# A change to a kernel

A Trainium2 kernel in Tile. Each change is traced through the code before it is run; then its result is given, and at the end why.

## The inputs

From the reference program:

~~~python
kernel_name = 'mk_gnn_preln_d4_gnn_r8_f17e12'
~~~

The reference program's inputs, by name, type and shape:

~~~text
x: float32 [256, 768]
src: int32 [4352]
dst: int32 [4352]
edge_type_3: int32 [4352]
edge_type_4: int32 [4352]
L0_gnn_query_embs: float32 [8, 64, 768]
L0_gnn_W_rel1: float32 [3, 768, 768]
L0_gnn_W_root1: float32 [768, 768]
L0_gnn_b1: float32 [768]
L0_gnn_W_rel2: float32 [3, 768, 768]
L0_gnn_W_root2: float32 [768, 768]
L0_gnn_b2: float32 [768]
L0_gnn_Wg: float32 [768, 1536]
L0_gnn_bg: float32 [768]
L0_gnn_Wq: float32 [768, 1536]
L0_gnn_bq: float32 [768]
L1_gnn_W1: float32 [4, 768, 768]
L1_gnn_root1: float32 [768, 768]
L1_gnn_b1: float32 [768]
L1_gnn_W2: float32 [4, 768, 768]
L1_gnn_root2: float32 [768, 768]
L1_gnn_b2: float32 [768]
L1_gnn_W3: float32 [4, 768, 768]
L1_gnn_root3: float32 [768, 768]
L1_gnn_b3: float32 [768]
L2_gnn_W1: float32 [768, 256]
L2_gnn_a_src1: float32 [4, 64]
L2_gnn_a_dst1: float32 [4, 64]
L2_gnn_b1: float32 [256]
L2_gnn_W2: float32 [256, 256]
L2_gnn_a_src2: float32 [1, 256]
L2_gnn_a_dst2: float32 [1, 256]
L2_gnn_b2: float32 [256]
L2_gnn_Wm1: float32 [256, 256]
L2_gnn_bm1: float32 [256]
L2_gnn_Wm2: float32 [256, 768]
L2_gnn_bm2: float32 [768]
L3_gnn_W1: float32 [768, 768]
L3_gnn_a_src1: float32 [8, 96]
L3_gnn_a_dst1: float32 [8, 96]
L3_gnn_b1: float32 [768]
L3_gnn_W2: float32 [768, 768]
L3_gnn_a_src2: float32 [1, 768]
L3_gnn_a_dst2: float32 [1, 768]
L3_gnn_b2: float32 [768]
~~~

## The kernel

This version passes the check below. Parts that the changes do not touch are left out, as marked.

~~~python
from collections import deque
from contextlib import ExitStack
import numpy as np
import concourse.bass as bass
import concourse.tile as tile
from concourse import mybir
F32 = mybir.dt.float32
FR = mybir.dt.float32r
BF = mybir.dt.bfloat16
I32 = mybir.dt.int32
AF = mybir.ActivationFunctionType
OP = mybir.AluOpType
AX = mybir.AxisListType
N, D, E = 256, 768, 4352
KC = D // 128
NE = E // 128
CB = 384
BIASES = ["L0_gnn_b1", "L0_gnn_b2", "L0_gnn_bg", "L0_gnn_bq", "L1_gnn_b1", "L1_gnn_b2",
          "L1_gnn_b3", "L2_gnn_bm1", "L2_gnn_bm2"]
MARKS = []
GATE_LAG, GATE_HOLD = 3, 2
GATE_FILL, GATE_OUT, GATE_POOL = (8, 3.1, 1.7), 53, (0,)
def half(mh):
    return slice(mh * 128, mh * 128 + 128)
class Ordered:
    def __init__(self, net, engine):
        self.net, self.engine = net, engine
    def __getattr__(self, name):
        f = getattr(self.engine, name)
        def call(*a, **kw):
            r = f(*a, **kw)
            if self.net.ordered:
                self.net.tc.keep_in_program_order(r)
            return r
        return call
class Engines:
    def __init__(self, net, nc):
        for n in ("tensor", "vector", "scalar", "gpsimd", "sync"):
            setattr(self, n, Ordered(net, getattr(nc, n)))
class Net:
    def __init__(self, ctx, tc, d):
# ... lines 42 to 44 left out
        pool = lambda name, bufs, **kw: ctx.enter_context(tc.tile_pool(name=name, bufs=bufs, **kw))
        self.const = pool("const", 1)
        self.ws = pool("ws", 2)
        self.wp = pool("wp", 4)
# ... lines 49 to 51 left out
        self.ps = pool("ps", 1, space=bass.MemoryType.PSUM)
        self.psv = ctx.enter_context(ExitStack())
        self.stream, self.staged, self.fed = deque(), deque(), deque()
    def mark(self, name):
        MARKS.append((int(self.tc.nc.get_next_instruction_name().split('-')[1]), name))
    def psum(self):
        self.psv.close()
        self.pv = self.psv.enter_context(self.tc.tile_pool(name="psv", bufs=1, space=bass.MemoryType.PSUM))
    def pa(self):
        return self.pv.tile([128, 1024], F32, name="pA", bufs=3)
    def p1(self):
        return self.pv.tile([128, 512], F32, name="pS", bufs=6)
    def pb(self):
        return self.ps.tile([128, 512], F32, name="pB", bufs=2)
    def accs(self, mhs=(0, 1)):
        return {m: [self.p1()[:, :CB] for _ in range(2)] for m in mhs}
    def nat(self, tags=("nh", "nl")):
        return tuple(self.act.tile([128, 2, D], FR, name=n, tag=n) for n in tags)
    def split(self, hi, lo, src, relu=False, eng="av"):
        nc = self.nc
        hf = hi.bitcast(F32)
        if relu:
            nc.scalar.activation(hi, src, AF.Relu)
            nc.vector.scalar_tensor_tensor(lo, src, 0.0, hf, op0=OP.max, op1=OP.subtract)
            return
        if eng[0] == "a":
            nc.scalar.activation(hi, src, AF.Copy)
        else:
            nc.vector.tensor_copy(hi, src)
        (nc.vector if eng[1] == "v" else nc.gpsimd).tensor_tensor(lo, src, hf, OP.subtract)
    def constants(self):
        nc, d, c = self.nc, self.d, self.const
        st = self.act.tile([128, 2 * D], F32, name="h")
        self.ident = c.tile([128, 128], F32, name="ident")
        nc.scalar.dma_start(out=self.ident, in_=d["c_ident"])
        self.red = c.tile([128, 32], F32, name="red")
# ... lines 88 to 94 left out
        self.E = c.tile([96, 512], FR, name="E")
        nc.scalar.activation(self.E, st[:96, :512], AF.Copy)
        self.bsel = c.tile([48, 16], FR, name="bsel")
        nc.vector.tensor_copy(self.bsel, st[:48, 512:528])
        self.identr = c.tile([128, 128], FR, name="identr")
        nc.vector.tensor_copy(self.identr, self.ident)
        self.identb = c.tile([128, 128], BF, name="identb")
        nc.vector.tensor_copy(self.identb, self.ident)
        self.bh = c.tile([48, D], FR, name="bh")
        nc.vector.memset(self.bh.bitcast(F32), 0.0)
        self.split(self.bh[:16], self.bh[32:48], bs)
        self.ones = c.tile([128, 1], F32, name="ones")
        nc.vector.memset(self.ones, 1.0)
    def bias(self, out, name, c0, c1):
        i = BIASES.index(name)
        self.nc.tensor.matmul(out, self.bsel[:, i:i + 1].to_broadcast([48, 128]), self.bh[:, c0:c1],
                              start=True, stop=False)
    def bias_all(self, acc, name):
        for mh in acc:
            for cb in range(2):
                self.bias(acc[mh][cb], name, cb * CB, cb * CB + CB)
    def feed_parts(self, eng="av", parts=1):
        if not self.staged and not self.stream:
            return []
        todo = deque()
        self.fed.append((todo, {}))
        def step(i):
            def f():
                t = self.splitting(todo)
                a = t["a"]
                n = -(-a // parts)
                k = slice(i * n, min(i * n + n, a))
                if k.stop > k.start:
                    self.split(t["h"][:, k], t["l"][:, k], t["st"][:, k], eng=eng)
                if i == parts - 1:
                    self.prefetch()
            return f
        todo.extend(step(i) for i in range(parts))
        return [lambda: todo and todo.popleft()()] * parts
    def splitting(self, todo):
        t = next(t for q, t in self.fed if q is todo)
        if not t:
            self.prefetch()
            st, a, c = self.staged.popleft()
            h, l = (self.wp.tile([128, 2 * D], FR, name=n, tag=n)[:, :a * c].rearrange("p (a c) -> p a c", c=c)
                    for n in ("wh", "wl"))
            t.update(st=st, a=a, h=h, l=l)
        return t
    def feed(self, eng="av", parts=1):
        for f in self.feed_parts(eng, parts):
            f()
    def prefetch(self):
        while self.stream and len(self.staged) < 2:
            ap = self.stream.popleft()
            a, c = ap.shape[1], ap.shape[2]
            st = self.ws.tile([128, 2 * D], F32, name="wst", tag="wst")[:, :a * c].rearrange("p (a c) -> p a c", c=c)
            self.nc.sync.dma_start(out=st, in_=ap)
            self.staged.append((st, a, c))
    def take(self, n=1):
        out = []
        for _ in range(n):
            if not self.fed:
                self.feed()
            todo, t = self.fed[0]
            while todo:
                todo.popleft()()
            self.fed.popleft()
            out.append([(t["h"][:, j], t["l"][:, j]) for j in range(t["a"])])
        return out
# ... lines 164 to 167 left out
        gate = cols("L0_gnn_Wg_t") + cols("L0_gnn_Wq_t") + cols("L0_gnn_Wq_b")
# ... lines 169 to 180 left out
    def dense(self, *a, **kw):
        for _ in self.dense_gen(*a, **kw):
            pass
    def dense_gen(self, acc, th, tl, w, start, stop, mhs=(0, 1), cbs=(0, 1), cw=CB, feed=False):
        nc = self.nc
        for i, g in enumerate(w):
# ... lines 187 to 199 left out
    def tr_tiles(self, kcs=KC, tags=("th", "tl")):
        return tuple(self.act.tile([128, kcs, N], FR, name=n, tag=n) for n in tags)
    def transpose(self, t, nh, nl, kcs=KC, mhs=(0, 1), psum=None):
        nc = self.nc
        th, tl = t
        kg = min(3, kcs)
        for k in range(0, kcs, kg):
            for mh in mhs:
                p = (psum or self.pb)()[:, :kg * 128].rearrange("p (k m) -> p k m", m=128)
                for j in range(kg):
                    fs = half(k + j)
                    self.nc.tensor.matmul(p[:, j], nh[:, mh, fs], self.identr, start=True, stop=False)
                    self.nc.tensor.matmul(p[:, j], nl[:, mh, fs], self.identr, start=False, stop=True)
                self.split(th[:, k:k + kg, half(mh)], tl[:, k:k + kg, half(mh)], p)
        return t
    def evac(self, t, acc, mh):
        for cb in range(2):
            cs = slice(cb * CB, cb * CB + CB)
            self.split(t[0][:, mh, cs], t[1][:, mh, cs], acc[mh][cb], relu=True)
    def layernorm(self, x, out, mh, y):
        nc = self.nc
        nh, nl = out
        st = self.sm.tile([128, 2, 6], F32, name="ln_st")
        for i in range(2):
            nc.vector.bn_stats(st[:, i], x[:, mh, i * CB:i * CB + CB])
        mv = self.sm.tile([128, 2], F32, name="ln_mv")
        nc.vector.bn_aggr(mv, st)
        r = self.sm.tile([128, 3], F32, name="ln_r")
        v, z, t = (r[:, i:i + 1] for i in range(3))
        nc.vector.tensor_scalar(v, mv[:, 1:2], 1e-5, None, op0=OP.add)
        zi = z.bitcast(I32)
        nc.vector.tensor_scalar(zi, v.bitcast(I32), 1, None, op0=OP.arith_shift_right)
        nc.vector.tensor_scalar(zi, zi, -1.0, 1597463007.0, op0=OP.mult, op1=OP.add)
        for _ in range(4):
            nc.vector.scalar_tensor_tensor(t, z, v, z, op0=OP.mult, op1=OP.mult)
            nc.vector.tensor_scalar(t, t, -0.5, 1.5, op0=OP.mult, op1=OP.add)
            nc.vector.tensor_tensor(z, z, t, OP.mult)
        nc.vector.tensor_scalar(y, x[:, mh], mv[:, 0:1], z, op0=OP.subtract, op1=OP.mult)
        self.split(nh[:, mh], nl[:, mh], y, relu=True)
    def edges_load(self):
        nc, d = self.nc, self.d
        e = self.cp.tile([128, 4, NE], I32, name="e_i")
        for i, n in enumerate(("src", "dst", "edge_type_3", "edge_type_4")):
            nc.sync.dma_start(out=e[:, i], in_=d[n].rearrange("(p c) -> p c", c=NE))
        self.ef = self.cp.tile([128, 4, NE], F32, name="e_f")
        nc.vector.tensor_copy(self.ef, e)
        io_i = self.cp.tile([128, N], I32, name="io_i")
        nc.gpsimd.iota(io_i, pattern=[[1, N]], base=0, channel_multiplier=0)
        self.io = self.cp.tile([128, N], BF, name="io")
        nc.vector.tensor_copy(self.io, io_i)
    def edges(self):
        nc = self.nc
        f, io = self.ef, self.io
        w = self.cp.tile([128, 3, NE], F32, name="e_w")
        t = self.cp.tile([128, NE], F32, name="e_t")
# ... lines 255 to 258 left out
        ns = self.cp.tile([128, NE], F32, name="e_ns")
        nc.vector.tensor_scalar(ns, f[:, 0], -1.0, None, op0=OP.mult)
        V, B = [], []
        p = [self.pa() for _ in range(2)]
        for hf in range(2):
            c0, c1 = hf * NE // 2, (hf + 1) * NE // 2
            for c in range(c0, c1):
                os_ = self.cp.tile([128, N], BF, name="oh_s", bufs=2)
                od = self.cp.tile([128, 3, N], BF, name="oh_d", bufs=2)
                if c % 2:
                    ot = self.cp.tile([128, N], BF, name="oh_t", bufs=2)
# ... lines 270 to 276 left out
                for sh in range(2):
                    for i, (o, m) in enumerate(((p[sh][:, :512], od[:, 0:2]), (p[sh][:, 512:768], od[:, 2]))):
                        nc.tensor.matmul(o, os_[:, half(sh)], m, start=c == c0, stop=c == c1 - 1)
            pool = self.cp if hf else self.ck
            v = pool.tile([128, 2, 3, N], F32, name=f"cv{hf}")
            b = pool.tile([128, 2, 3, N], F32, name=f"cb{hf}")
# ... lines 283 to 285 left out
            for sh in range(2):
                vs = v[:, sh].rearrange("p a b -> p (a b)")
                bs = b[:, sh].rearrange("p a b -> p (a b)")
                if hf:
                    nc.vector.tensor_scalar(bs, vs, 1.0 / 4096.0, -0.266, op0=OP.mult, op1=OP.add)
                    nc.vector.tensor_scalar(bs, bs, 12582912.0, None, op0=OP.add)
                    nc.vector.tensor_scalar(bs, bs, 12582912.0, None, op0=OP.subtract)
                else:
                    nc.scalar.activation(bs, vs, AF.Copy, scale=1.0 / 4096.0, bias=-0.266)
                    nc.scalar.activation(bs, bs, AF.Copy, bias=12582912.0)
                    nc.scalar.activation(bs, bs, AF.Copy, bias=-12582912.0)
            V.append(v)
            B.append(b)
        lo, hi = V[0], B[0]
        for sh in range(2):
# ... lines 301 to 304 left out
        self.tot = self.ck.tile([128, 2, N], F32, name="tot")
        tmp = self.cp.tile([128, 2, N], F32, name="c_tmp")
# ... lines 307 to 309 left out
        c32 = self.ck.tile([128, 2, N], F32, name="c32")
# ... lines 311 to 314 left out
    def adj_tiles(self, R):
        return [self.aj.tile([128, 2, R, N], FR, name=n, tag=n) for n in ("ah", "al")]
    def adjacency(self, cs, tmp, per=None):
        nc = self.nc
        R = len(cs)
# ... lines 320 to 327 left out
        inv = self.sm.tile([128, 4 * R], F32, name="inv", bufs=1)
        nc.vector.tensor_scalar(inv[:, ::2], p[:, :4 * R:2], 1.0, None, op0=OP.max)
        nc.vector.reciprocal(inv[:, ::2], inv[:, ::2])
        for r, c in enumerate(cs):
# ... lines 332 to 335 left out
            a = tmp.tile([128, 2, N], F32, name="an")
            nc.vector.tensor_tensor(a, c, p[:, None, :].to_broadcast([128, 2, N]), OP.mult)
            if per is None:
                self.split(ah[:, :, r], al[:, :, r], a)
            else:
                h = tmp.tile([128, 2, N], FR, name="ahr", bufs=2)
                l = tmp.tile([128, 2, N], FR, name="alr", bufs=2)
                self.split(h, l, a)
                per(r, h, l)
        if per is None:
            return ah, al
    def counts_late(self):
        nc = self.nc
        self.a4 = [self.dram.tile([128, 2, 4, N], F32, name=f"a4{i}") for i in range(2)]
        def put(r, ah, al):
            nc.sync.dma_start(out=self.a4[0][:, :, r], in_=ah.bitcast(F32))
            nc.sync.dma_start(out=self.a4[1][:, :, r], in_=al.bitcast(F32))
        self.adjacency(self.c4, self.lt, per=put)
        self.cnt = self.const.tile([128, 2, N], F32, name="cnt")
# ... lines 355 to 359 left out
        nc.scalar.activation(self.cnt, p.rearrange("p (a b) -> p a b", b=N), AF.Copy)
    def adj4(self):
        t = self.adj_tiles(4)
        for a, src in zip(t, self.a4):
            self.nc.gpsimd.dma_start(out=a, in_=src.bitcast(FR))
        return t
    def aggregate(self, nh, nl, adj, Y, R):
        nc = self.nc
        ah, al = adj
        Yh, Yl = Y
        RN = R * N
        for k in range(KC):
            fs = half(k)
            for b0 in range(0, RN, 512):
                b1 = min(b0 + 512, RN)
                o = self.p1()[:, :b1 - b0]
                for sh in range(2):
                    hs = ah[:, sh].rearrange("p r n -> p (r n)")[:, b0:b1]
                    ls = al[:, sh].rearrange("p r n -> p (r n)")[:, b0:b1]
                    nc.tensor.matmul(o, nh[:, sh, fs], hs, start=sh == 0, stop=False)
                    nc.tensor.matmul(o, nh[:, sh, fs], ls, start=False, stop=False)
                    nc.tensor.matmul(o, nl[:, sh, fs], hs, start=False, stop=sh == 1)
                self.split(Yh[:, k, b0:b1], Yl[:, k, b0:b1], o)
    def rgcn(self, x, bias, adj, R, early=(0,), fill=None, tr=("th", "tl"), prev=None):
        Y = (self.yp.tile([128, KC, R * N], FR, name="Yh"), self.yp.tile([128, KC, R * N], FR, name="Yl"))
        t = self.tr_tiles(tags=tr)
        if prev:
            self.join(t, x, *prev)
        else:
            self.transpose(t, *x, mhs=early)
        acc = self.accs(early)
        self.bias_all(acc, bias)
        late = tuple(m for m in (0, 1) if m not in early)
        w = self.take(3)
        self.dense(acc, *t, w, False, False, mhs=early, feed=not late)
        self.aggregate(*x, adj, Y, R)
        if late:
            self.transpose(t, *x, mhs=late)
            a2 = self.accs(late)
            self.bias_all(a2, bias)
            acc.update(a2)
            self.dense(acc, *t, w, False, False, mhs=late, feed=True)
        for r in range(R):
            y = [a[:, :, r * N:(r + 1) * N] for a in Y]
            w = self.take(3)
            if r < R - 1:
                self.dense(acc, *y, w, False, False, feed=True)
            if fill:
                fill(r)
        self.dense(acc, *y, w, False, True, mhs=(0,))
        return acc, self.dense_gen(acc, *y, w, False, True, mhs=(1,))
    def join(self, t, x, acc, rest, feeds=3):
        self.evac(x, acc, 0)
        for _ in range(2):
            next(rest)
        self.transpose(t, *x, mhs=(0,))
        for i in range(3):
            if i < feeds:
                self.feed(self.eng)
            for _ in range(2):
                next(rest, None)
        self.evac(x, acc, 1)
    def queries(self):
        nc, d = self.nc, self.d
        self.T = self.dram.tile([8, 96, 4 * D], F32, name="T_scr")
        qh = self.qp.tile([128, KC, 512], FR, name="qh")
        ql = self.qp.tile([128, KC, 512], FR, name="ql")
        for k in range(0, KC, 2):
            s = self.ws.tile([128, 2 * D], F32, name="wst", tag="wst")[:, :1024].rearrange("p (a c) -> p a c", c=512)
            nc.sync.dma_start(out=s, in_=d["qT"][:, k:k + 2])
            self.split(qh[:, k:k + 2], ql[:, k:k + 2], s, eng="ap")
        for cb in range(3):
            w, = self.take()
            gh = self.qp.tile([128, 8, 4, 32], FR, name="gh", bufs=2)
            gl = self.qp.tile([128, 8, 4, 32], FR, name="gl", bufs=2)
            for t in range(4):
                ts = half(t)
                p = self.pb()[:, :256]
                self.bias(p, "L0_gnn_bg", cb * 256, cb * 256 + 256)
                for kc in range(KC):
                    h, l = w[kc]
                    nc.tensor.matmul(p, qh[:, kc, ts], h, start=False, stop=False)
                    nc.tensor.matmul(p, qh[:, kc, ts], l, start=False, stop=False)
                    nc.tensor.matmul(p, ql[:, kc, ts], h, start=False, stop=kc == KC - 1)
                self.split(gh[:, :, t], gl[:, :, t], p.rearrange("p (a b) -> p a b", b=32))
            for i, g in enumerate((gh, gl)):
                nc.sync.dma_start(out=self.T[:, 64 + i * 16:80 + i * 16, cb * 1024:(cb + 1) * 1024],
                                  in_=g.rearrange("p a t f -> p (a t f)").bitcast(F32))
            self.feed(self.eng)
    def product(self, p, th, tl, mh, w, start):
        nc = self.nc
        for kc in range(KC):
            h, l = w[kc]
            for n, (x, y) in enumerate(((th, h), (th, l), (tl, h))):
                nc.tensor.matmul(p, x[:, kc, half(mh)], y, start=start and kc == 0 and n == 0, stop=kc == KC - 1 and n == 2)
                if kc < KC - 1 or n < 2:
                    yield
    def gate_hg(self, mh, t, w, gp, T, done):
        nc = self.nc
        for c in range(3):
            p = self.pb()[:, :256]
            yield from self.product(p, *t, mh, w[c], True)
            def evac(c=c, p=p):
                hc = gp.tile([128, 256], F32, name="hc", bufs=2)
# ... lines 464 to 466 left out
                if b0 in T:
                    for a in (0, 4):
                        o = [T[b0][i * 32:i * 32 + 32, c * 1024 + a * 128:c * 1024 + (a + 4) * 128].rearrange(
                            "p (a t f) -> p a t f", t=4, f=32) for i in range(2)]
                        self.split(o[0], o[1], v[:32, a:a + 4].to_broadcast([32, 4, 4, 32]))
                    b0 += 1
                v = v.to_broadcast([128, 8, 4, 32])
                if c % 2:
                    g = [self.act.tile([128, 8, 4, 32], FR, name=n, tag=n) for n in ("nh", "nl")]
                else:
                    g = gp.tile([128, 2, 8, 4, 32], FR, name="g", tag="g")
                    g = [g[:, 0], g[:, 1]]
                self.split(g[0], g[1], v, eng="vp")
                for i in range(2):
                    nc.sync.dma_start(out=self.T[b0:mh * 4 + 4, i * 32:i * 32 + 32, c * 1024:(c + 1) * 1024],
                                      in_=g[i][b0 % 4 * 32:].rearrange("p a t f -> p (a t f)").bitcast(F32))
                if mh == 1:
                    done()
            yield evac
    def gate_top(self, at, t, done):
        nc = self.nc
        for c in range(3):
            w, = self.take()
            cs = slice(c * 256, c * 256 + 256)
            for mh in range(2):
                p = self.pb()[:, :256]
                self.bias(p, "L0_gnn_bq", cs.start, cs.stop)
                yield from self.product(p, *t, mh, w, False)
                def evac(p=p, mh=mh, cs=cs):
                    nc.scalar.activation(at[:, mh, cs], p, AF.Copy)
                    if mh == 1:
                        done()
                yield evac
    def gate_out(self, mh, h, at, q, w, gp, outs, resid, psum, done=None):
        nc = self.nc
        ms = half(mh)
        ts = []
        for c in range(4):
            if c < 3:
                p = psum()
                for i in range(2):
                    k = 2 * c + i
                    nc.tensor.matmul(p[:, half(i)], q[0][:, k, ms], self.identr, start=True, stop=False)
                    nc.tensor.matmul(p[:, half(i)], q[1][:, k, ms], self.identr, start=False, stop=True)
                def evac(p=p, c=c):
                    t = gp.tile([128, 256], F32, name="g_t", bufs=2)
                    nc.scalar.activation(t, p[:, :256], AF.Tanh)
                    nc.gpsimd.tensor_tensor(t, t, h[:, mh, c * 256:c * 256 + 256], OP.subtract)
                    ts.append(t)
                yield evac
            if c > 0:
                acc = psum()[:, :256]
                yield from self.product(acc, *q, mh, w[c - 1], True)
                def evac(c=c - 1, acc=acc):
                    cs = slice(c * 256, c * 256 + 256)
                    a = gp.tile([128, 256], F32, name="g_a", bufs=2)
                    nc.vector.tensor_tensor(a, acc, at[:, mh, cs], OP.add)
                    nc.scalar.activation(a, a, AF.Sigmoid)
                    nc.vector.tensor_tensor(a, a, ts[c], OP.mult)
                    nc.vector.tensor_tensor(a, a, h[:, mh, cs], OP.add)
                    if resid is None:
                        self.split(outs[0][:, mh, cs], outs[1][:, mh, cs], a)
                    else:
                        nc.vector.tensor_tensor(resid[:, mh, cs], resid[:, mh, cs], a, OP.add)
                    if done:
                        done(c)
                yield evac
    def gate(self, prev, gp, resid=None, half_done=None):
        nc, d = self.nc, self.d
        acc, rest = prev
        fill, deferred, pieces = [], [], deque()
        T, Q, P, qi, qt, wq, outs = {}, {}, {}, {}, [], [], []
        clock = [0]
        def pump(n):
            while n > 0 and fill:
                e = next(fill[0], self)
                if e is self:
                    fill.pop(0)
                    continue
                n -= 1
                if e:
                    deferred.append(e)
                    break
            return n
        def settle():
            while deferred:
                deferred.pop(0)()
        def load(b, r0=0):
            T[b] = gp.tile([96, 4 * D], FR, name="T", bufs=2)
            nc.gpsimd.dma_start(out=T[b][r0:], in_=self.T[b, r0:].bitcast(FR))
            Q[b] = gp.tile([128, 24, 16], F32, name="Q", bufs=2)
            nc.sync.dma_start(out=Q[b], in_=d["qP"][b])
        def more():
            pieces.extend((clock[0] + GATE_LAG, f) for f in self.feed_parts("vp", 3))
        def reduce(g, l):
            b, cg, lh = g // 4, g // 2 % 2, g % 2
            if g % 4 == 0 and l == 0:
                qi[b] = self.pb()
            Pv = P[g].rearrange("p (c j) l n -> p c j l n", j=4)
            for j in range(4):
                o = qi[b][j * 32:j * 32 + 32, :384].rearrange("p (c l n) -> p c l n", l=2, n=32)[:, cg * 3:cg * 3 + 3]
                nc.tensor.matmul(o, self.red, Pv[:, :, j, l:l + 2], start=g % 4 == 0 and l == 0,
                                 stop=g % 4 == 3 and l == 6, tile_position=(0, j * 32), skip_group_check=True)
            if g % 4 == 3 and l == 6:
                def evac():
                    if not qt:
                        qt.extend(self.tr_tiles(tags=("nh", "nl")))
                    qv = qi[b][:, :384].rearrange("p (c l n) -> p c l n", l=2, n=32)
                    q2 = self.sm.tile([128, KC, 32], F32, name="q2", bufs=2)
                    nc.scalar.activation(q2, qv[:, :, 0], AF.Copy)
                    nc.vector.tensor_tensor(q2, q2, qv[:, :, 1], OP.add)
                    ns = slice(b * 32, b * 32 + 32)
                    self.split(qt[0][:, :, ns], qt[1][:, :, ns], q2)
                deferred.append(evac)
        warm = self.sm.tile([128, 1], F32, name="warm", bufs=1)
        nc.scalar.activation(warm, self.ones, AF.Sigmoid)
        load(0, 64)
        x = self.nat()
        t = self.tr_tiles()
        self.join(t, x, acc, rest, 2)
        h = self.act.tile([128, 2, D], F32, name="h")
        at = gp.tile([128, 2, D], F32, name="at")
        for mh in range(2):
            for cb in range(2):
                nc.scalar.activation(h[:, mh, cb * CB:cb * CB + CB], acc[mh][cb], AF.Relu)
        wg = self.take(3)
        fill += [self.gate_hg(0, t, wg, gp, T, None), self.gate_hg(1, t, wg, gp, {}, more), self.gate_top(at, t, more)]
        more()
        pump(18)
        settle()
        self.transpose(t, *x, mhs=(1,), psum=self.p1)
        pump(18)
        self.psum()
        todo, due, hold = [], 0., 0
        for i in range(96):
            clock[0] = i
            g, s = i // 3, i % 3
            b, cg, lh = g // 4, g // 2 % 2, g % 2
            if s == 0:
                P[g] = gp.tile([128, 12, 8, 32], F32, name="P", tag="P", bufs=3)
            p = self.pa()
            for j in range(4):
                fb = cg * 12 + s * 4 + j
                nc.tensor.matmul(p[:, j * 256:j * 256 + 256], T[b][:, half(fb)],
                                 self.E[:, lh * 256:lh * 256 + 256], start=True, stop=True)
            settle()
            o = P[g][:, s * 4:s * 4 + 4]
            f0 = cg * 12 + s * 4
            qa = Q[b][:, f0:f0 + 4, lh * 8:lh * 8 + 8][:, :, :, None].to_broadcast([128, 4, 8, 32])
            if s in GATE_POOL:
                nc.scalar.activation(o.rearrange("p a l n -> p (a l n)"), p, AF.Sigmoid)
                nc.gpsimd.tensor_tensor(o, o, qa, OP.mult)
            else:
                nc.scalar.activation(p, p, AF.Sigmoid)
                nc.vector.tensor_tensor(o, p.rearrange("p (a l n) -> p a l n", a=4, n=32), qa, OP.mult)
            if i == 5 or i % 12 == 1 and 0 < b < 7:
                load(b + 1)
            if pieces and pieces[0][0] <= i:
                pieces.popleft()[1]()
            if s == 2:
                todo += [(g, l) for l in (0, 2, 4, 6)]
            n = 2
            while todo and (n and i >= 3 * todo[0][0] + 2 + GATE_LAG and i >= hold):
                g2, l2 = todo.pop(0)
                reduce(g2, l2)
                n -= 1
                if g2 % 4 == 3 and l2 == 6:
                    hold = i + GATE_HOLD
            if i == GATE_OUT:
                if resid is None:
                    outs.extend(self.nat(("th", "tl")))
                wq += self.take(3)
                fill.append(self.gate_out(0, h, at, qt, wq, gp, outs, resid, self.pb))
            due = min(due + (GATE_FILL[0] if i < 5 else GATE_FILL[1] if i < GATE_OUT else GATE_FILL[2]), 9)
            if due >= 1 and i < 95:
                n = int(due)
                due -= n - pump(n)
        settle()
        for a in todo:
            reduce(*a)
        settle()
        while fill:
            pump(10 ** 6)
            settle()
        self.psum()
        if half_done:
            half_done(h[:, 0])
        fill.append(self.gate_out(1, h, at, qt, wq, gp, outs, resid, self.p1, lambda c: self.feed(self.eng)))
        last = []
        while fill:
            pump(10 ** 6)
            for f in last:
                f()
            last, deferred[:] = deferred[:], []
        for f in last:
            f()
        self.h = h
        return outs
    def att_vec(self, ap, asrc, adst, H, tmp):
        nc = self.nc
        kcs, cols = ap.shape[1], ap.shape[2]
        C = cols // H
        ab = tmp.tile([128, 2, cols], F32, name="att_b", tag="att_b")
        for i, a in enumerate((asrc, adst)):
            nc.gpsimd.dma_start(out=ab[:, i], in_=a.rearrange("h c -> (h c)")[None, :].to_broadcast([128, cols]))
        wa = tmp.tile([128, kcs, 2 * H], F32, name="att_w", tag="att_w")
        yield
        for k in range(kcs):
            if k % 2 == 0:
                s = tmp.tile([128, 2, cols], F32, name="att_s", tag="att_s")
                nc.gpsimd.dma_start(out=s, in_=ap[:, k:k + 2])
                yield
            ts = []
            for i in range(2):
                t = tmp.tile([128, cols], F32, name="att_t", tag="att_t", bufs=2)
                nc.gpsimd.tensor_tensor(t, s[:, k % 2], ab[:, i], OP.mult)
                ts.append(t)
            yield
            for i in range(2):
                nc.vector.tensor_reduce(wa[:, k, i * H:(i + 1) * H], ts[i].rearrange("p (h c) -> p h c", c=C),
                                        AX.X, OP.add)
        i = len(self.wa)
        h = self.const.tile([128, kcs, 2 * H], FR, name=f"wah{i}")
        l = self.const.tile([128, kcs, 2 * H], FR, name=f"wal{i}")
        self.split(h, l, wa)
        self.wa.append((h, l))
    def bcast(self, ap, pool, name):
        t = pool.tile([128, ap.shape[0]], F32, name=name)
        self.nc.sync.dma_start(out=t, in_=ap[None, :].to_broadcast([128, ap.shape[0]]))
        return t
    def gat(self, t, w, wa, cols, H, cnt, neg, pool, emit):
        nc = self.nc
        C = cols // H
        th, tl = t
        w = [g for a in w for g in a]
        kcs = len(w)
        ats = self.sm.tile([128, 2, 2 * H], F32, name="ats", bufs=1)
        ad2 = self.sm.tile([128, 2, H], F32, name="ad2", bufs=1)
        p = self.pb()
        for mh in range(2):
            o = p[:, mh * 2 * H:(mh + 1) * 2 * H]
            for kc in range(kcs):
                for n, (x, y) in enumerate(((th, wa[0]), (th, wa[1]), (tl, wa[0]))):
                    nc.tensor.matmul(o, x[:, kc, half(mh)], y[:, kc], start=kc == 0 and n == 0,
                                     stop=kc == kcs - 1 and n == 2)
        nc.vector.tensor_copy(ats, p[:, :4 * H].rearrange("p (m h) -> p m h", m=2))
        nc.vector.tensor_scalar(ad2, ats[:, :, H:], 0.2, None, op0=OP.mult)
        C2 = C + 2
        hh = pool.tile([128, 2, H, C2], FR, name="hh", tag="hh")
        hl = pool.tile([128, 2, H, C2], FR, name="hl", tag="hl")
# ... lines 717 to 721 left out
        def project(c0, mh):
            p = self.pb()[:, :cw]
            for kc in range(kcs):
                for n, (x, y) in enumerate(((th, w[kc][0]), (th, w[kc][1]), (tl, w[kc][0]))):
                    nc.tensor.matmul(p, x[:, kc, half(mh)], y[:, c0:c0 + cw], start=kc == 0 and n == 0,
                                     stop=kc == kcs - 1 and n == 2)
            if H > 1:
                hs = slice(c0 // C, (c0 + cw) // C)
                self.split(hh[:, mh, hs, :C], hl[:, mh, hs, :C], p.rearrange("p (h c) -> p h c", c=C))
            else:
                self.split(hh[:, mh, 0, c0:c0 + cw], hl[:, mh, 0, c0:c0 + cw], p)
        Ph = pool.tile([128, H, 2, N], FR, name="Ph", tag="Ph")
        Pl = pool.tile([128, H, 2, N], FR, name="Pl", tag="Pl")
        hp = min(H, 2)
        def weights(h0):
            ab = [self.p1().rearrange("p (h s) -> p h s", s=N)[:, :hp] for _ in range(2)]
            es = []
            for dh in range(2):
                for h in range(hp):
                    for sh in range(2):
                        nc.tensor.matmul(ab[dh][:, h, half(sh)],
                                         ats[:, sh, h0 + h:h0 + h + 1].to_broadcast([128, 128]),
                                         self.ident, start=h == 0 and sh == 0, stop=False, skip_group_check=True)
                nc.tensor.matmul(ab[dh], self.identb, neg[:, dh][:, None, :].to_broadcast([128, hp, N]), start=False,
                                 stop=True, skip_group_check=True)
                m = self.sm.tile([128, 4, hp], F32, name="g_m", bufs=3)
# ... lines 748 to 751 left out
                e = pool.tile([128, hp, N], F32, name="g_e", tag="g_e", bufs=4)
                q = pool.tile([128, hp, N], F32, name="g_q", tag="g_q", bufs=2)
                for h in range(hp):
                    nc.scalar.activation(q[:, h], ab[dh][:, h], AF.Identity, scale=0.2,
                                         bias=ad2[:, dh, h0 + h:h0 + h + 1])
                    nc.vector.scalar_tensor_tensor(e[:, h], ab[dh][:, h], ats[:, dh, H + h0 + h:H + h0 + h + 1],
                                                   q[:, h], op0=OP.add, op1=OP.max)
                    nc.scalar.activation(e[:, h], e[:, h], AF.Exp, bias=m[:, 3, h:h + 1])
                nc.gpsimd.tensor_tensor(e, e, cnt[:, dh][:, None, :].to_broadcast([128, hp, N]), OP.mult)
                es.append(e)
            return es
        def turn(h0, es):
            for h in range(hp):
                pt = self.pb().rearrange("p (s d) -> p s d", d=N)
                for dh in range(2):
                    for sh in range(2):
                        nc.tensor.transpose(pt[:, sh, half(dh)], es[dh][:, h, half(sh)], self.ident)
                self.split(Ph[:, h0 + h], Pl[:, h0 + h], pt)
        def sums(bk, dh, rz):
            p = self.pb()
# ... lines 772 to 794 left out
        rzs = [self.sm.tile([128, H], F32, name="g_rz") for _ in range(2)]
# ... lines 796 to 808 left out
    def mask(self, cnt, pool):
        t = pool.tile([128, 2, N], BF, name="neg")
        self.nc.vector.tensor_scalar(t, cnt, 0.0, -1e30, op0=OP.is_equal, op1=OP.mult)
        return t
    def residual(self, X, acc):
        for mh in range(2):
            for cb in range(2):
                x = X[:, mh, cb * CB:cb * CB + CB]
                self.nc.vector.tensor_tensor(x, acc[mh][cb], x, OP.add)
    def layer2(self, X):
        nc, d, tc = self.nc, self.d, self.tc
        with tc.tile_pool(name="l2", bufs=1) as pool:
            b1, b2 = self.bcast(d["L2_gnn_b1"], pool, "b1"), self.bcast(d["L2_gnn_b2"], pool, "b2")
            cnt = pool.tile([128, 2, N], F32, name="cnt2")
# ... lines 823 to 828 left out
            h = self.act.tile([128, 2, D], F32, name="h")
# ... lines 830 to 832 left out
            for i, (n, H, b) in enumerate((("L2_gnn_W1", 4, b1), ("L2_gnn_W2", 1, b2))):
                x = self.nat()
                def emit(dh, c0, p, rz):
                    hs, cc = p.shape[1], p.shape[2]
                    s = slice(c0, c0 + hs * cc)
                    r = pool.tile([128, hs, cc], F32, name="g_r", tag="g_r", bufs=2)
                    rf = r.rearrange("p h c -> p (h c)")
                    if H == 1:
                        nc.vector.scalar_tensor_tensor(rf, p[:, 0], rz, b[:, s], op0=OP.mult, op1=OP.add)
                    else:
                        nc.vector.tensor_tensor(r, p, rz[:, :, None].to_broadcast([128, hs, cc]), OP.mult)
                        nc.vector.tensor_tensor(rf, rf, b[:, s], OP.add)
                    self.split(x[0][:, dh, s], x[1][:, dh, s], rf, relu=True)
                self.gat(t, self.take(), self.wa[i], 256, H, cnt, neg, pool, emit)
                t = self.transpose(self.tr_tiles(2), *x, 2)
            acc = {mh: [self.p1()[:, :256]] for mh in range(2)}
            for mh in range(2):
                self.bias(acc[mh][0], "L2_gnn_bm1", 0, 256)
            self.dense(acc, *t, self.take(), False, True, cbs=(0,), cw=256)
            x = self.nat()
            for mh in range(2):
                self.split(x[0][:, mh, :256], x[1][:, mh, :256], acc[mh][0], relu=True)
            t = self.transpose(self.tr_tiles(2), *x, 2)
            acc = self.accs()
            self.bias_all(acc, "L2_gnn_bm2")
            self.dense(acc, *t, self.take(), False, True)
            self.residual(X, acc)
    def layer3(self, X):
        nc, d, tc = self.nc, self.d, self.tc
        out = d["out"]
        with tc.tile_pool(name="l3", bufs=1) as pool:
            b1, b2 = self.bcast(d["L3_gnn_b1"], pool, "b1"), self.bcast(d["L3_gnn_b2"], pool, "b2")
            neg = self.mask(self.cnt, pool)
            x = self.nat()
            h = self.act.tile([128, 2, D], F32, name="h")
            for mh in range(2):
                self.layernorm(X, x, mh, h[:, mh])
            t = self.transpose(self.tr_tiles(), *x)
            x = self.nat()
            def emit1(dh, c0, p, rz):
                hs, cc = p.shape[1], p.shape[2]
                s = slice(c0, c0 + hs * cc)
                r, m, e = (pool.tile([128, hs, cc], F32, name=f"g_r{i}", tag=f"g_r{i}", bufs=2)[:] for i in range(3))
                flat = lambda a: a.rearrange("p h c -> p (h c)")
                nc.vector.tensor_tensor(r, p, rz[:, :, None].to_broadcast([128, hs, cc]), OP.mult)
                r, m, e = flat(r), flat(m), flat(e)
# ... lines 879 to 882 left out
                nc.vector.scalar_tensor_tensor(r, e, -1.0, m, op0=OP.add, op1=OP.add)
                self.split(x[0][:, dh, s], x[1][:, dh, s], r)
            self.gat(t, self.take(3), self.wa[2], D, 8, self.cnt, neg, pool, emit1)
            t = self.transpose(self.tr_tiles(), *x)
            def emit2(dh, c0, p, rz):
                s = slice(c0, c0 + p.shape[2])
                r = pool.tile([128, p.shape[2]], F32, name="g_o", tag="g_o", bufs=2)
                nc.vector.scalar_tensor_tensor(r, p[:, 0], rz, b2[:, s], op0=OP.mult, op1=OP.add)
                nc.vector.tensor_tensor(r, r, X[:, dh, s], OP.add)
                nc.sync.dma_start(out=out[half(dh), s], in_=r)
            self.gat(t, self.take(3), self.wa[3], D, 1, self.cnt, neg, pool, emit2)
    def out(self, t):
        self.nc.sync.dma_start(out=self.d["out"].rearrange("(m p) f -> p m f", p=128), in_=t)
    def relu(self, prev):
        for _ in prev[1]:
            pass
        h = self.act.tile([128, 2, D], F32, name="h")
        for mh in range(2):
            for cb in range(2):
                self.nc.scalar.activation(h[:, mh, cb * CB:cb * CB + CB], prev[0][mh][cb], AF.Relu)
        return h
def body(tc, d, upto=99):
    MARKS.clear()
    with ExitStack() as ctx:
# ... lines 907 to 910 left out
        k.plan()
        k.eng = "ap"
        k.aj = ctx.enter_context(tc.tile_pool(name="aj", bufs=1))
        ck = ExitStack()
        k.ck = ck.enter_context(tc.tile_pool(name="ck", bufs=1, side="right"))
        X = k.act.tile([128, 2, D], F32, name="X")
        with ExitStack() as s:
            k.qp = s.enter_context(tc.tile_pool(name="qp", bufs=1, side="right"))
            with tc.tile_pool(name="cp", bufs=1, side="right") as k.cp:
# ... lines 920 to 924 left out
            for mh in range(2):
                nc.sync.dma_start(out=X[:, mh], in_=d["x"][half(mh)])
            x = k.nat()
            h = k.act.tile([128, 2, D], F32, name="h")
            for mh in range(2):
                k.layernorm(X, x, mh, h[:, mh])
            k.mark("qg")
            k.queries()
        k.mark("adj3")
        A3 = k.adjacency(k.c3, k.ck)
        k.mark("rg1")
        with tc.tile_pool(name="yp", bufs=1) as k.yp, tc.tile_pool(name="lt", bufs=1) as k.lt:
            k.psum()
            prev = k.rgcn(x, "L0_gnn_b1", A3, 3, early=(0, 1), fill=lambda r: k.counts_late() if r == 0 else None)
        k.ordered = True
        k.eng = "av"
        ck.close()
        if upto == 1:
            return k.out(k.relu(prev))
        k.mark("gate1")
        with tc.tile_pool(name="gp", bufs=1) as gp:
            x = k.gate(prev, gp)
        if upto == 2:
            return k.out(x[0].bitcast(F32))
        k.mark("rg2")
        with tc.tile_pool(name="yp", bufs=1) as k.yp:
            prev = k.rgcn(x, "L0_gnn_b2", A3, 3, tr=("nh", "nl"))
        adj4 = k.adj4()
        if upto == 3:
            return k.out(k.relu(prev))
        k.mark("gate2")
        with tc.tile_pool(name="gp", bufs=1) as gp:
            def half_done(y):
                x.extend(k.nat(("th", "tl")))
                k.layernorm(X, x, 0, y)
            x = []
            k.gate(prev, gp, X, half_done)
        if upto == 4:
            return k.out(X)
        with tc.tile_pool(name="y4", bufs=1) as k.yp:
            k.mark("L1_1")
            k.layernorm(X, x, 1, k.h[:, 1])
            atts = [("L2_gnn_W1", "L2_gnn_a_src1", "L2_gnn_a_dst1", 4), ("L2_gnn_W2", "L2_gnn_a_src2", "L2_gnn_a_dst2", 1),
                    ("L3_gnn_W1", "L3_gnn_a_src1", "L3_gnn_a_dst1", 8), ("L3_gnn_W2", "L3_gnn_a_src2", "L3_gnn_a_dst2", 1)]
            def att():
                for w, s, t, H in atts:
                    yield from k.att_vec(d[w], d[s], d[t], H, k.yp)
            steps = att()
            prev = None
            for i in (1, 2, 3):
                k.mark(f"L1_{i}")
                if prev:
                    x = k.nat(("th", "tl"))
                prev = k.rgcn(x, f"L1_gnn_b{i}", adj4, 4, tr=("nh", "nl"), prev=prev)
            k.ordered = False
            for _ in steps:
                pass
            for _ in prev[1]:
                pass
            k.residual(X, prev[0])
        if upto == 5:
            return k.out(X)
        k.mark("L2")
        k.layer2(X)
        if upto == 6:
            return k.out(X)
        k.mark("L3")
        k.layer3(X)
def kmaj(w):
    w = np.asarray(w)
    return np.ascontiguousarray(w.reshape(w.shape[:-2] + (w.shape[-2] // 128, 128, w.shape[-1])).swapaxes(-3, -2))
def layouts(x):
    o = {}
    for n, a in x.items():
        a = np.asarray(a)
        if n in ("L0_gnn_Wg", "L0_gnn_Wq"):
            o[n + "_t"] = kmaj(a[:, :D].T)
            o[n + "_b"] = kmaj(a[:, D:].T)
        elif n == "L0_gnn_query_embs":
            qt = a.reshape(8, 4, 16, D).transpose(1, 0, 2, 3).reshape(512, D)
            o["qT"] = np.ascontiguousarray(qt.T.reshape(KC, 128, 512).swapaxes(0, 1))
            o["qP"] = np.ascontiguousarray(a.reshape(8, 4, 16, 24, 32).transpose(0, 1, 4, 3, 2).reshape(8, 128, 24, 16))
        elif a.ndim >= 2 and n not in ("x",) and "_a_" not in n:
            o[n] = kmaj(a)
        else:
            o[n] = np.ascontiguousarray(a)
    sel = np.zeros((96, 16, 32), np.float32)
    for i in range(32):
        sel[i, :, i] = sel[32 + i, :, i] = 1
    for i in range(16):
        sel[64 + i, i] = sel[80 + i, i] = 1
    bs = np.zeros((96, 16), np.float32)
    bs[:16] = bs[32:48] = np.eye(16)
    o["c_sel"] = np.concatenate([sel.reshape(96, 512), bs], axis=1)
    o["c_ident"] = np.eye(128, dtype=np.float32)
    o["c_red"] = np.ascontiguousarray(np.tile(np.eye(32, dtype=np.float32), (4, 1)))
    return o
def build(arrs, upto=99):
    import concourse.bacc as bacc
    nc = bacc.Bacc("TRN2", target_bir_lowering=False, num_devices=1)
    d, m = {}, {}
    for n, a in arrs.items():
        m[f"in_{n}_dram"] = a
        d[n] = nc.dram_tensor(f"in_{n}_dram", a.shape, mybir.dt.from_np(a.dtype), kind="ExternalInput").ap()
    d["out"] = nc.dram_tensor("out_0_dram", (N, D), F32, kind="ExternalOutput").ap()
    with tile.TileContext(nc) as tc:
        body(tc, d, upto)
    return nc, m
def kernel(**inputs):
    from concourse.bass_utils import run_bass_kernel_spmd as run
    nc, m = build(layouts(inputs))
    r = run(nc, [m], core_ids=[0])
    return r.results[0]["out_0_dram"]
~~~

## The check

Each version is built for the chip and then run in the instruction-level simulator with its race detector on. The run must end, and the outputs must be finite and agree with the reference within bounds. A version can fail by a data race, a semaphore race, a deadlock, NaN or inf, wrong values, a read of memory that it has not written, or a refusal by the build. The simulator fills memory that was never written with NaN and refuses most reads of bytes that still belong to an earlier tile. Tile gives a tile its slot at its first write; tiles of one tag take their slots in the order in which the code first writes them, while other ready work may be reordered; a deadlock over slots is found when the kernel is built. The race detector takes semaphore waits and drains, with what follows from them, as order. Queue order serves between TensorE's matmuls and transposes, except in the row-tile case below; on another engine it does not order a compute instruction's write after an earlier compute instruction's read, whatever the distance. It also counts as data races, when nothing orders them, two engines on one PSUM bank and 32-partition quadrant, reads included; two matmuls from different row tiles of one tiling mode into one bank and quadrant; and two Pool instructions in which different Q7 cores both read or both write the same 16 partitions, the cores being counted from each operand's start partition. A wait on an engine's compute instruction covers its earlier compute instructions. Most reads of SBUF or PSUM bytes last written under another tensor's name are refused, padding included.

## Change 1, to the kernel above

~~~diff
--- before.py
+++ after.py
@@ -18,8 +18,8 @@
 BIASES = ["L0_gnn_b1", "L0_gnn_b2", "L0_gnn_bg", "L0_gnn_bq", "L1_gnn_b1", "L1_gnn_b2",
           "L1_gnn_b3", "L2_gnn_bm1", "L2_gnn_bm2"]
 MARKS = []
-GATE_LAG, GATE_HOLD = 3, 2
-GATE_FILL, GATE_OUT, GATE_POOL = (8, 3.1, 1.7), 53, (0,)
+GATE_LAG, GATE_HOLD = 3, 3
+GATE_FILL, GATE_OUT, GATE_POOL = (8, 3.5, 1.7), 53, (0,)
 def half(mh):
     return slice(mh * 128, mh * 128 + 128)
 class Ordered:
@@ -380,12 +380,13 @@
                     nc.tensor.matmul(o, nh[:, sh, fs], ls, start=False, stop=False)
                     nc.tensor.matmul(o, nl[:, sh, fs], hs, start=False, stop=sh == 1)
                 self.split(Yh[:, k, b0:b1], Yl[:, k, b0:b1], o)
-    def rgcn(self, x, bias, adj, R, early=(0,), fill=None, tr=("th", "tl"), prev=None):
+    def rgcn(self, x, bias, adj, R, early=(0,), fill=None, tr=("th", "tl"), prev=None, t=None):
         Y = (self.yp.tile([128, KC, R * N], FR, name="Yh"), self.yp.tile([128, KC, R * N], FR, name="Yl"))
-        t = self.tr_tiles(tags=tr)
+        ready = t
+        t = t or self.tr_tiles(tags=tr)
         if prev:
             self.join(t, x, *prev)
-        else:
+        elif not ready:
             self.transpose(t, *x, mhs=early)
         acc = self.accs(early)
         self.bias_all(acc, bias)
@@ -424,6 +425,8 @@
         self.T = self.dram.tile([8, 96, 4 * D], F32, name="T_scr")
         qh = self.qp.tile([128, KC, 512], FR, name="qh")
         ql = self.qp.tile([128, KC, 512], FR, name="ql")
+        for _ in range(4):
+            self.feed(self.eng)
         for k in range(0, KC, 2):
             s = self.ws.tile([128, 2 * D], F32, name="wst", tag="wst")[:, :1024].rearrange("p (a c) -> p a c", c=512)
             nc.sync.dma_start(out=s, in_=d["qT"][:, k:k + 2])
@@ -476,7 +479,7 @@
                 else:
                     g = gp.tile([128, 2, 8, 4, 32], FR, name="g", tag="g")
                     g = [g[:, 0], g[:, 1]]
-                self.split(g[0], g[1], v, eng="vp")
+                self.split(g[0], g[1], v, eng="vv" if mh else "vp")
                 for i in range(2):
                     nc.sync.dma_start(out=self.T[b0:mh * 4 + 4, i * 32:i * 32 + 32, c * 1024:(c + 1) * 1024],
                                       in_=g[i][b0 % 4 * 32:].rearrange("p a t f -> p (a t f)").bitcast(F32))
@@ -597,7 +600,7 @@
         self.transpose(t, *x, mhs=(1,), psum=self.p1)
         pump(18)
         self.psum()
-        todo, due, hold = [], 0., 0
+        todo, due, hold, rest = [], 0., 0, 0
         for i in range(96):
             clock[0] = i
             g, s = i // 3, i % 3
@@ -621,7 +624,7 @@
                 nc.vector.tensor_tensor(o, p.rearrange("p (a l n) -> p a l n", a=4, n=32), qa, OP.mult)
             if i == 5 or i % 12 == 1 and 0 < b < 7:
                 load(b + 1)
-            if pieces and pieces[0][0] <= i:
+            if s == 1 and pieces and pieces[0][0] <= i:
                 pieces.popleft()[1]()
             if s == 2:
                 todo += [(g, l) for l in (0, 2, 4, 6)]
@@ -638,9 +641,11 @@
                 wq += self.take(3)
                 fill.append(self.gate_out(0, h, at, qt, wq, gp, outs, resid, self.pb))
             due = min(due + (GATE_FILL[0] if i < 5 else GATE_FILL[1] if i < GATE_OUT else GATE_FILL[2]), 9)
-            if due >= 1 and i < 95:
+            if due >= 1 and i < 95 and i >= rest:
                 n = int(due)
                 due -= n - pump(n)
+                if deferred:
+                    rest = i + 2
         settle()
         for a in todo:
             reduce(*a)
@@ -651,17 +656,21 @@
         self.psum()
         if half_done:
             half_done(h[:, 0])
-        fill.append(self.gate_out(1, h, at, qt, wq, gp, outs, resid, self.p1, lambda c: self.feed(self.eng)))
-        last = []
+        fill.append(self.gate_out(1, h, at, qt, wq, gp, outs, resid, self.p1))
         while fill:
             pump(10 ** 6)
-            for f in last:
-                f()
-            last, deferred[:] = deferred[:], []
-        for f in last:
-            f()
+            if len(deferred) > 1 + (not fill):
+                deferred.pop(0)()
+        while len(deferred) > 1:
+            deferred.pop(0)()
         self.h = h
-        return outs
+        x = outs or self.x
+        t = self.tr_tiles(tags=("nh", "nl"))
+        self.transpose(t, *x, mhs=(0,))
+        settle()
+        for _ in range(3):
+            self.feed(self.eng)
+        return x, t
     def att_vec(self, ap, asrc, adst, H, tmp):
         nc = self.nc
         kcs, cols = ap.shape[1], ap.shape[2]
@@ -943,22 +952,21 @@
             return k.out(k.relu(prev))
         k.mark("gate1")
         with tc.tile_pool(name="gp", bufs=1) as gp:
-            x = k.gate(prev, gp)
+            x, t = k.gate(prev, gp)
         if upto == 2:
             return k.out(x[0].bitcast(F32))
         k.mark("rg2")
         with tc.tile_pool(name="yp", bufs=1) as k.yp:
-            prev = k.rgcn(x, "L0_gnn_b2", A3, 3, tr=("nh", "nl"))
+            prev = k.rgcn(x, "L0_gnn_b2", A3, 3, t=t)
         adj4 = k.adj4()
         if upto == 3:
             return k.out(k.relu(prev))
         k.mark("gate2")
         with tc.tile_pool(name="gp", bufs=1) as gp:
             def half_done(y):
-                x.extend(k.nat(("th", "tl")))
-                k.layernorm(X, x, 0, y)
-            x = []
-            k.gate(prev, gp, X, half_done)
+                k.x = k.nat(("th", "tl"))
+                k.layernorm(X, k.x, 0, y)
+            x, t = k.gate(prev, gp, X, half_done)
         if upto == 4:
             return k.out(X)
         with tc.tile_pool(name="y4", bufs=1) as k.yp:
@@ -975,7 +983,7 @@
                 k.mark(f"L1_{i}")
                 if prev:
                     x = k.nat(("th", "tl"))
-                prev = k.rgcn(x, f"L1_gnn_b{i}", adj4, 4, tr=("nh", "nl"), prev=prev)
+                prev = k.rgcn(x, f"L1_gnn_b{i}", adj4, 4, tr=("nh", "nl"), prev=prev, t=t if i == 1 else None)
             k.ordered = False
             for _ in steps:
                 pass
~~~

### Trace

1. The diff in order, without judgement.
 - Constants: `GATE_HOLD` goes 2 to 3 and `GATE_FILL[1]` goes 3.1 to 3.5. Only pacing of `reduce` and `pump` is touched.
 - `rgcn`: a new argument `t`, which skips `tr_tiles` and the early `transpose`.
 - `queries`: four calls of `self.feed(self.eng)` before the `qT` loads. Tags `wst` (pool `ws`, 2 slots) and `wh`/`wl` (pool `wp`, 4 slots each) are touched.
 - `gate_hg`: the low part of `g` for `mh` 1 moves from Pool to Vector.
 - `gate`: the local `rest` becomes an integer; pieces run only when `s == 1`; pumping pauses after a deferred evacuation.
 - `gate` tail: evacuations are drained in another order, tags `nh`/`nl` are allocated for `t`, half 0 is transposed through `pB`, then three feeds follow.
 - `body`: the new `x, t` return is passed to both `rgcn` users, and `k.x` replaces `x.extend`.

2. The constants and `rest`. Question: is the generator `rest` still needed after `todo, due, hold, rest = [], 0., 0, 0`? Its only use in `gate` is `self.join(t, x, acc, rest, 2)`, which runs earlier, and `pump` does not name it. Inside `join`, `next(rest)` runs twice and `next(rest, None)` six times. Closed by the position of `join`.

3. `queries`, the first feeds. Lines 907 to 910 and 920 to 924 of `body` and most of `plan` are left out. Take first the case with nothing staged or fed at entry.
 - Feed 1: `splitting` finds `t` empty and calls `prefetch`, whose loop `while self.stream and len(self.staged) < 2` writes wst1 and wst2 by DMA. wst1 is popped and split into wh1/wl1. `if i == parts - 1: self.prefetch()` then writes wst3.
 - Feed 2 splits wst2 into wh2/wl2 and prefetches wst4.
 - Feed 3 splits wst3 into wh3/wl3 and prefetches wst5.
 - Feed 4 splits wst4 into wh4/wl4 and prefetches wst6.
 The stream is long enough: `queries` alone takes three entries, and the first `rgcn` takes three plus 3 x 3 more, so at least 15 exist in all.

4. State after the four feeds: `staged` holds wst5 and wst6, which are the two slots of `self.ws = pool("ws", 2)`. `fed` holds four groups, which are the four slots of `self.wp = pool("wp", 4)` for `wh` and likewise for `wl`. No printed line has read wh1 to wh4 yet.

5. The next line is `s = self.ws.tile([128, 2 * D], F32, name="wst", tag="wst")`, followed by `nc.sync.dma_start(out=s, in_=d["qT"][:, k:k + 2])`. This is wst7, first written after wst5 and wst6 in code order. It needs the slot of one of those two. Question: when is one of them released?
 - Their readers are the splits of feeds 5 and 6.
 - In `cb` 0, `w, = self.take()` finds `fed` non-empty and takes group 1 without a new feed. Feed 5 is the `self.feed(self.eng)` at the end of `cb` 0.
 - Feed 5 writes wh5/wl5. With four slots per tag, that needs wh1/wl1 (or a later group, which is used later still) to be released.

6. Question: when is wh1 released? Its readers are the matmuls of `cb` 0: `nc.tensor.matmul(p, qh[:, kc, ts], h, ...)` for `t` 0 to 3 and `kc` 0 to 5, with `h, l = w[kc]`. They read every `kc` of `qh` and `ql`. Those bytes come from `self.split(qh[:, k:k + 2], ql[:, k:k + 2], s, eng="ap")` for `k` 0, 2 and 4, which are wst7, wst8 and wst9.

7. The chain closes: the DMA into wst7 waits for the split of wst5 (or wst6); that split waits for a `wh` slot; the slot waits for the `cb` 0 matmuls; those wait for `qh` and `ql`; those wait for wst7. Could the scheduler escape by moving other ready work forward? Feed 5 can be moved before the `qT` load, but it has no free `wh` slot. wst7 cannot go before wst5, because tiles of one tag are first written in code order. No member of the ring is ready on any schedule.

8. Question: could a hidden line relieve it? A prefetch before `queries` only advances the same loads. An earlier feed would leave even fewer free `wh` slots, and at most two wst tiles are staged in every case. The old order does not form the ring: with no four feeds ahead, `wh` slots stay free for any splits that release `wst`, and the `qT` tiles can follow those splits. The difference is the four occupied `wh` slots.

9. The remaining places, briefly.
 - `gate_hg`: `g[1]` is SBUF FR, the source is an SBUF view `v`, and VectorE may do the subtract. With both operands on Vector, the scheduler-made waits order it. Lines 464 to 466 are left out.
 - `gate` tail: `t` reuses `nh`/`nl` held by `qt`; all `product` reads of `q` are issued before `tr_tiles`, and the held evacuation reads only `acc`, `at`, `ts`, `h`. It touches half 1 while the transpose reads half 0 of `x`. Closed by `mhs=(0,)`.
 - Gate 2: `outs` is empty, so `x = self.x`, whose half 0 is written by `half_done` before the transpose. Half 1 is written by `k.layernorm(X, x, 1, k.h[:, 1])` before the late transpose in `rgcn`.
 - `rgcn` with `t` given reads half 0 first, and late half 1 is still transposed by `self.transpose(t, *x, mhs=late)`. For `i` 2 and 3, `t` is None and `join` fills it.
 - The three feeds replace the three that `done` gave, so the count of held groups stays the same.

10. Weighing: the later hunks show no fault in the printed lines. The slot ring in `queries` between `wst` (2 slots) and `wh`/`wl` (4 slots) holds on every schedule and is met while slots are being allocated. The forecast is a deadlock, found when the kernel is built.

Verdict before the run: it deadlocks (chance of passing: 4 in 100).

### Result

The version deadlocked.

~~~text
DeadlockException: Deadlock detected!
Tile pB_703 (needed by I-704, InstMatmult from kernel.py::31) is waiting for a slot of tag 'pB' (without tag= or offset=, a tile's tag is its name) of pool 'ps' (bufs=2); all of that tag's slots are held by pB_659, pB_681.
Tile wh_749 (needed by I-751, InstActivation from kernel.py::31) is waiting for a slot of tag 'wh' (without tag= or offset=, a tile's tag is its name) of pool 'wp' (bufs=4); all of that tag's slots are held by wh_621, wh_627, wh_633, wh_639.
Tile wst_645 (needed by I-646, InstDMACopy from kernel.py::31) is waiting for a slot of tag 'wst' (without tag= or offset=, a tile's tag is its name) of pool 'ws' (bufs=2); all of that tag's slots are held by wst_637, wst_643.
If the tiles on a line above must be live at the same time, raise bufs= for their tag or give some of them another tag.
  line 1043, in kernel: nc, m = build(layouts(inputs))
  line 1038, in build: with tile.TileContext(nc) as tc:
~~~

## Trying a fix

Steps 3 to 7 found this. wst_645, the first `qT` tile, waits behind wst_637 and wst_643; their splits need wh_749 and its successor, while wh_621 to wh_639 await matmuls that need `qh`. The repair must load `qT` before four groups fill `wp`.

~~~diff
--- before.py
+++ after.py
@@ -426,10 +426,10 @@
         qh = self.qp.tile([128, KC, 512], FR, name="qh")
         ql = self.qp.tile([128, KC, 512], FR, name="ql")
-        for _ in range(4):
-            self.feed(self.eng)
         for k in range(0, KC, 2):
             s = self.ws.tile([128, 2 * D], F32, name="wst", tag="wst")[:, :1024].rearrange("p (a c) -> p a c", c=512)
             nc.sync.dma_start(out=s, in_=d["qT"][:, k:k + 2])
             self.split(qh[:, k:k + 2], ql[:, k:k + 2], s, eng="ap")
+        for _ in range(4):
+            self.feed(self.eng)
         for cb in range(3):
             w, = self.take()
~~~

The three `qT` tiles are now written before the four feeds, and any tile staged earlier still finds a free `wh` slot for its split. Feed 5 then waits only for the `cb` 0 matmuls, whose `qh` and `ql` no longer wait on it. Four groups stay fed into `rgcn`; three are taken and one carried, as after the gate. The risk is a feed in the left-out lines of `dense`, or a fault in the gate tail that the build stop hid. Chance of passing: 85 in 100.

The patched version passed the check.

The run confirms that the build ends and the check passes; no run on a chip was made. The patch cures the fault for the check and keeps all four feeds, giving up only their place ahead of the `qT` loads.

The first cause says wh_621 to wh_639 await "matmuls that need `qh`": wh_639 is group 4, and no `queries` matmul reads it. "The repair must load `qT`" first is too strong: a fifth `wh`/`wl` slot would open the ring, if space allows. The forecast's "waits only for the `cb` 0 matmuls" omits the subtract in `split`, which reads the `wh` tile through `hf`.

## Why change 1 failed

The deciding rule comes from the stated check: tiles of one tag are first written in code order, over a fixed count of slots. The `qT` tile therefore cannot pass the staged `wst` tiles, whose splits need `wh` slots. Before the change those slots were free, so any staged tiles could be split and released. In the patched order the `qT` splits take no `wh` slot and release `wst` by themselves.

On a chip. The build stops while the instructions are being ordered, so no program exists and nothing reaches a chip.

The trace in hindsight. Steps 4 to 7 decided it. The message confirms both slot waits; the link through the `cb` 0 matmuls and `qh` is read from the code. Step 3's starting case, nothing staged or fed, rested on left-out lines; the message shows the same slots held, whatever was staged at entry. The pB wait was not named.

Two details are false. Step 4 says that no printed line has read wh1 to wh4, and step 6 names only the `cb` 0 matmuls as readers of wh1; the subtract in `split` reads each `wh` tile too, through `hf`. That read waits for nothing in the circle, so the circle stands. Step 9 says "the held evacuation reads only `acc`, `at`, `ts`, `h`". In the second gate it also reads and writes `resid[:, mh, cs]`, and in the first it writes `outs` and reads `outs[0]` back in `split`, both for half 1. The conclusion there, resting on `mhs=(0,)`, is unaffected. The other hunks that step 9 closes are kept by the patched version and were run only together.

To carry over. When prefetching feeds are put ahead of another load that shares their staging tag, count the slots held in both the staging and the split tags, then check whether the next release depends on that very load.
